# A change to a kernel

A Trainium2 kernel in raw Bass. Each change is traced through the code before it is run; then its result is given, and at the end why.

## The inputs

From the reference program:

~~~python
kernel_name = 'mk_cond_resid_d4_seqx_r4_53b054'
~~~

The reference program's inputs, by name, type and shape:

~~~text
x: float32 [8, 256, 1024]
condB_coeff: float32 [8]
condB_codebook: float32 [8]
itok_B_0_23: int32 [8]
itok_B_4_50: int32 [8]
mask_Bx4096x4096_ik1: int32 [8, 1024, 1024]
L0_cond_W: float32 [1024, 1024]
L0_cond_b: float32 [1024]
L1_cond_weight: float32 [1024, 1024]
L1_cond_scale_log: float32 [1024, 8, 1]
L1_cond_lora_A: float32 [64, 1024]
L1_cond_lora_B: float32 [1024, 64]
L2_cond_W: float32 [1024, 1024]
L2_cond_b: float32 [1024]
L2_cond_lora_As: float32 [32, 1024, 16]
L2_cond_lora_Bs: float32 [32, 16, 1024]
L3_cond_A: float32 [64, 1024, 16]
L3_cond_B: float32 [64, 16, 1024]
~~~

## The kernel

This version passes the check below. Parts that the changes do not touch are left out, as marked.

~~~python
import concourse.bass as bass
from concourse import mybir
from contextlib import ExitStack
F32 = mybir.dt.float32
F32R = mybir.dt.float32r
I32 = mybir.dt.int32
U32 = mybir.dt.uint32
ALU = mybir.AluOpType
ACT = mybir.ActivationFunctionType
AXX = mybir.AxisListType.X
class Order:
    def __init__(self, engine, sem):
# ... lines 13 to 18 left out
    def rebase(self, base):
        self.base, self.n = base, 0
def cond_resid_chain(nc, x, coeff, codebook, tok2, tok3, mask, w0, b0, w1, scale_log, lora_a, lora_b,
                     w2, b2, a2, bb2, a3, bb3, out):
    NB, T, D = x.shape
    P = 128
    KT = D // P
    R = a2.shape[2]
    RL = lora_a.shape[0]
    NBR = NB * R
    TT = T // P
    HALF = D // 2
    HT = KT // 2
    NCB = codebook.shape[0]
    NTH = NCB - 1
    EXT = D + 2 * NBR
    G = KT
    MR = 4
    L1_SCALE, L2_SCALE = 0.5, 2.0
# ... lines 38 to 50 left out
    def at(name, shape, dt, offset):
        return nc.alloc_sbuf_tensor_at(name, shape, dt, offset=offset)
    KB = 1024
    reg_p = base
    reg_ce = reg_p + 64 * KB
    reg_z1 = reg_ce + 16 * KB
# ... lines 57 to 61 left out
    Ph = at("P_hi", [P, KT, D], F32R, reg_p)
    Pl = at("P_lo", [P, KT, D], F32R, reg_p + 32 * KB)
    Ceh = at("C_hi", [P, KT, 2, NB, R], F32R, reg_ce)
    Cel = at("C_lo", [P, KT, 2, NB, R], F32R, reg_ce + 8 * KB)
# ... lines 66 to 77 stand in the diff
    gah = at("ga_hi", [P, D], F32R, reg_p + 16 * KB)
# ... lines 79 to 84 stand in the diff
    Mh = at("m_hi", [P, MR, HALF], F32R, reg_z1 + 32 * KB)
    Ml = at("m_lo", [P, MR, HALF], F32R, reg_z1 + 40 * KB)
    xTh = at("x_t_hi", [P, KT, T], F32R, reg_z1 + 48 * KB)
    xTl = at("x_t_lo", [P, KT, T], F32R, reg_z1 + 56 * KB)
    x1h = at("x1_t_hi", [P, KT, T], F32R, reg_z1 + 64 * KB)
    x1l = at("x1_t_lo", [P, KT, T], F32R, reg_z1 + 72 * KB)
    ring_i = at("mask_ring", [P, MR, D], I32, reg_ring)
    ring_f = at("merged_ring", [P, MR, D], F32, reg_ring)
# ... lines 93 to 95 left out
    w0_out = at("w0_out", [P, D], F32, reg_ring + 8 * KB)
    w0n = at("w0_nat", [P, KT, P], F32, reg_ring + 12 * KB)
    raw = at("w1_raw", [P, 2, HT, P], F32, reg_z3)
    wn = at("w1_norm", [P, 2, HT, P], F32, reg_z3 + 4 * KB)
    term_a = at("term_a", [P, HALF], F32, lo + 28 * KB)
    term_d = at("term_d", [P, HALF], F32, lo + 30 * KB)
    W1h = at("w1_hi", [P, KT, P], F32R, reg_z3 + 8 * KB)
    W1l = at("w1_lo", [P, KT, P], F32R, reg_z3 + 12 * KB)
    acc = at("acc", [P, 2, HALF], F32, reg_z3 + 16 * KB)
# ... lines 105 to 120 left out
    ident = const("ident", [P, P])
# ... lines 122 to 134 left out
    rs = const("scale_recip", [P, KT, G])
    rs_now = const("scale_recip_now", [P, KT])
    yc = const("y_col", [P, 1])
    tok = const("tokens", [P, 2, NB], I32)
    batch_off = const("batch_offset", [P, NB], I32)
    row_no = const("row_number", [P, 1], I32)
    slot_off = const("slot_offset", [P, 2, NB])
    slot_own = const("slot_own", [P, 2])
    rows = const("table_rows", [P, 2], U32)
    with ExitStack() as ctx:
        def sem(name):
            return ctx.enter_context(nc.semaphore(name))
        bank = [ctx.enter_context(nc.psum_tensor(f"bank{i}", [P, 512], F32)) for i in range(3)]
        dps = [ctx.enter_context(nc.psum_tensor(f"delta{i}", [P, D], F32)) for i in range(2)]
        bank += [dps[0][:, 0:512], dps[0][:, 512:1024], dps[1][:, 0:512], dps[1][:, 512:1024]]
        bank += [ctx.enter_context(nc.psum_tensor("bank7", [P, 512], F32))]
        s = {n: sem(n) for n in """small_in late_in lora_b_in lora_a_in w1_in0 w1_in1 a2_in b2_in a3_in b3_in w0_in w0_out_stored g_stored y_stored
# ... lines 152 to 158 stand in the diff
        w0t_in = [sem(f"w0t_in{t}") for t in range(KT)]
        mask_in = [sem(f"mask_in{t}") for t in range(MR)]
        w1_in = [s["w1_in0"], s["w1_in1"]]
        out_stored = [s["out_st0"], s["out_st1"]]
# ... lines 163 to 168 stand in the diff
            def row(v):
                return v.rearrange("(o n) -> o n", o=1)
            sp.dma_start(cb[:, :], row(codebook).broadcast_to([P, NCB])).then_inc(s["small_in"], 16)
            sp.dma_start(sc[:, :, :], scale_log.rearrange("(t p) g o -> p t (g o)", p=P)).then_inc(s["small_in"], 16)
# ... lines 173 to 178 left out
            def raw_next(g, ahead, h):
                src = w1_cols[h, bass.ds(g + ahead, 1)].rearrange("g p t c -> (g p) t c")
# ... lines 181 to 185 left out
            sp.dma_start(w0n[:, :, :], w0_cols[0]).then_inc(s["w0_in"], 16)
            sp.wait_ge(s["tok_in"], 32)
            for b in range(NB):
                slot = sp.value_load(tok[0:1, 0, b:b + 1], min_val=0, max_val=a2.shape[0] - 1)
                sp.dma_start(a2n[:, :, b, :], a2_rows[bass.ds(slot, 1)].rearrange("s p t r -> (s p) t r")).then_inc(s["a2_in"], 16)
# ... lines 191 to 195 left out
            sp.dma_start(cf[:, :], row(coeff).broadcast_to([P, NB])).then_inc(s["late_in"], 16)
            sp.dma_start(b0c[:, :], b0.rearrange("(t p) -> p t", p=P), allow_slow_non_contiguous=True).then_inc(s["late_in"], 16)
            def group(g, load_w1, load_w0):
                if load_w1:
                    for h in range(2):
                        raw_next(g, 3, h)
                if load_w0:
                    src = w0_cols[bass.ds(g + 1, 1)].rearrange("k p t c -> (k p) t c")
                    sp.wait_ge(s["w0_tr"], 2 * g + 2)
                    sp.dma_start(w0n[:, :, :], src).then_inc(s["w0_in"], 16)
                sp.wait_ge(s["w0_evac"], 2 * (g + 1))
                sp.dma_start(w0t_dram[bass.ds(g, 1)].rearrange("k p n -> (k p) n"), w0_out[:, :]).then_inc(s["w0_out_stored"], 16)
            def load_x(b):
                sp.dma_start(xn[:, :, :], x_rows[b] if isinstance(b, int) else x_rows[bass.ds(b, 1)].rearrange("b p t n -> (b p) t n")).then_inc(s["x_in"], 16)
            def load_mask(b, k):
                src = mask_rows[b, k] if isinstance(b, int) else mask_rows[bass.ds(b, 1), k].rearrange("b p n -> (b p) n")
                sp.dma_start(ring_i[:, k % MR], src).then_inc(mask_in[k % MR], 16)
            def load_w0t(k):
                sp.wait_ge(s["p_used"], KT * (G - 1) + k + 1)
                sp.dma_start(w0t[:, k], w0t_dram[k]).then_inc(w0t_in[k], 16)
            group(0, True, True)
# ... lines 217 to 222 stand in the diff
                sp.dma_start(g_dram[:, part, 0], ga[:, :].bitcast(F32)).then_inc(s["g_stored"], 16)
                sp.dma_start(g_dram[:, part, 1], a3p[:, :].bitcast(F32)).then_inc(s["g_stored"], 16)
            sp.wait_ge(s["y_stored"], 16)
# ... lines 226 to 232 stand in the diff
            load_x(0)
            group(G - 2, False, True)
            sp.wait_ge(s["eff_set"], 2 * G)
            load_mask(0, 0)
            load_mask(0, 1)
            sp.wait_ge(s["w0_out_stored"], 16 * (G - 1))
# ... lines 239 to 241 left out
            group(G - 1, False, False)
            for k in range(before_last, G - 1):
                load_w0t(k)
            sp.wait_ge(s["w0_out_stored"], 16 * G)
# ... lines 246 to 248 left out
            def store(b, t):
                for h in range(2):
                    sp.wait_ge(s["out_added"], 4 * b + 2 * t + h + 1)
                    dst = out_rows[b, t, h] if isinstance(b, int) else out_rows[bass.ds(b, 1), t, h].rearrange("b p n -> (b p) n")
                    sp.dma_start(dst, staged[:, h]).then_inc(out_stored[h], 16)
# ... lines 254 to 283 left out
        def _(pool):
# ... lines 285 to 293 left out
            nc.gpsimd.affine_select(out=own[:, :, :], in_=own[:, :, :], compare_op=ALU.is_ge, fill=0.0, base=R - 1,
                                    pattern=[[R, NB], [0, R]], channel_multiplier=-1).then_inc(s["own_set"], 1)
            nc.gpsimd.iota(batch_off[:, :], pattern=[[-R, NB]], base=0, channel_multiplier=0).then_inc(s["numbers_set"], 1)
            nc.gpsimd.iota(row_no[:, :], pattern=[[0, 1]], base=0, channel_multiplier=1).then_inc(s["numbers_set"], 1)
            pool.wait_ge(s["rows_set"], 1)
            nc.gpsimd.indirect_dma_start(b3n[:, :], None, bb3.rearrange("s r n -> (s r) n"),
                                         bass.IndirectOffsetOnAxis(rows[:, 1:2], 0)).then_inc(s["b3_in"], 16)
            nc.gpsimd.indirect_dma_start(b2n[:, :], None, bb2.rearrange("s r n -> (s r) n"),
                                         bass.IndirectOffsetOnAxis(rows[:, 0:1], 0)).then_inc(s["b2_in"], 16)
            step = Order(pool, s["pool_step"])
            def w2_eye(t):
                pool.wait_ge(w2_in[t], 16)
                blk = w2n[:, t, t * P:(t + 1) * P]
                nc.gpsimd.tensor_tensor(blk, blk, ident[:, :], ALU.add).then_inc(s["w2_eye"], 1)
            def sums(q, h):
                n = 2 * q + h
                pl = pooled[:, h]
                for i, (count, part) in enumerate(((2, term_b[:, :]), (4, term_c[:, :]), (5, term_d[:, :]), (6, term_b[:, :]))):
                    pool.wait_ge(s["terms"], 6 * n + count)
                    if i:
                        step.wait()
# ... lines 315 to 331 stand in the diff
            for t in range(5, KT):
                w2_eye(t)
            sums(0, 1)
# ... lines 335 to 357 stand in the diff
                    pool.wait_ge(s["p_ready"], 3 * G)
                    pool.wait_ge(s["p_hi"], 3 * G)
                else:
                    pool.wait_ge(s["u_done"], b)
                for j in range(4):
                    src = (Ceh if j < 3 else Cel)[:, :, :, bass.ds(b, 1), :].rearrange("p k s b r -> p k s (b r)").bitcast(F32)
                    ins = nc.gpsimd.tensor_copy(Cb[:, :, j], src)
                    ins.then_inc(s["c_ready"], 1)
            batch(0, first=True)
            with pool.Fori(1, NB) as b:
                batch(b)
        @block.scalar
        def _(act):
            for i, v in enumerate((tok2, tok3)):
                act.dma_start(tok[:, i], v.rearrange("(o n) -> o n", o=1).broadcast_to([P, NB])).then_inc(s["tok_in"], 16)
            act.wait_ge(s["small_in"], 32)
            nc.scalar.activation(sc[:, :, :], sc[:, :, :], ACT.Exp).then_inc(s["scale_set"], 1)
            def scaled(q, h, first=False):
                if h == 0:
                    if not first:
                        act.wait_ge(s["scaled"], KT * q)
                        act.wait_ge(s["scale_set"], 1)
                    nc.scalar.copy(sc_now[:, :], sc[:, :, bass.ds(q, 1)].rearrange("p t g -> p (t g)")).then_inc(s["scale_now"], 1)
                    act.wait_ge(s["scale_now"], q + 1)
                act.wait_ge(s["pool_added"], 2 * q + h + 1)
                for t in range(HT):
                    blk = pooled[:, h, t * P:(t + 1) * P]
                    nc.scalar.activation(blk, blk, ACT.Copy, scale=sc_now[:, h * HT + t:h * HT + t + 1]).then_inc(s["scaled"], 1)
            def norm(q, h, first=False):
                if h == 0:
                    if not first:
                        act.wait_ge(s["normed"], KT * q)
                    else:
                        act.wait_ge(s["recip_set"], 1)
                    nc.scalar.copy(rs_now[:, :], rs[:, :, bass.ds(q, 1)].rearrange("p t g -> p (t g)")).then_inc(s["rs_now_set"], 1)
                    act.wait_ge(s["rs_now_set"], q + 1)
                act.wait_ge(s["raw_used"], 2 * q + h + 1)
# ... lines 395 to 409 stand in the diff
                        nc.scalar.copy(dst, bank[n][:, :]).then_inc(s["p_hi"], 1)
                    else:
                        act.wait_ge(s["p_used"], KT * (g + 1))
                        dst = Ceh[:, bass.ds(g, 1)].rearrange("p k s b r -> p (k s b r)")
                        nc.scalar.copy(dst, bank[n][:, 0:2 * NBR]).then_inc(s["p_hi"], 1)
            def w0_evac(g, h, first=False):
                act.wait_ge(s["w0_tr"], 2 * g + h + 1)
                if not first:
                    act.wait_ge(s["w0_out_stored"], 16 * g)
                nc.scalar.copy(w0_out[:, h * 512:(h + 1) * 512], bank[7][:, :]).then_inc(s["w0_evac"], 1)
            def w2_hi(t):
                for h in range(2):
                    i = 2 * t + h
                    act.wait_ge(s["w2_tr"], i + 1)
                    nc.scalar.copy(Wh[:, h * HT:(h + 1) * HT, t * P:(t + 1) * P], bank[W2RING[i % 3]][:, :]).then_inc(s["w2_hi"], 1)
            def b3_set(h):
                act.wait_ge(s["b3_tr"], h + 1)
                nc.scalar.copy(b3t[:, h * HT:(h + 1) * HT, :], bank[MISC][:, :]).then_inc(s["b3_set"], 1)
            def b2_set(h):
                act.wait_ge(s["b2_tr"], h + 1)
                nc.scalar.mul(b2t[:, h * HT:(h + 1) * HT, :], bank[MISC][:, :], L2_SCALE).then_inc(s["b2_set"], 1)
# ... lines 431 to 434 left out
            for h in range(2):
                norm(0, h, first=True)
# ... lines 437 to 440 left out
            b3_set(1)
            w2_hi(3)
            b2_set(0)
            w2_hi(4)
# ... lines 445 to 491 stand in the diff
                nc.scalar.activation(ring_f[:, k % MR], ring_i[:, k % MR], ACT.Identity,
                                     bias=now[:, 1:2], scale=now[:, 0:1]).then_inc(s["s_set"], 1)
            def m_hi(b, k, first):
                act.wait_ge(s["v_set"], KT * b + k + 1)
                for h in range(2):
# ... lines 497 to 499 left out
                    nc.scalar.copy(Mh[:, n % MR], ring_f[:, k % MR, h * HALF:(h + 1) * HALF]).then_inc(s["h_set"], 1)
            def x_hi(b, parts=range(4)):
                for i in parts:
                    act.wait_ge(s["t_done"], 4 * b + i + 1)
                    nc.scalar.copy(xTh[:, 2 * i:2 * i + 2, :], bank[6 + i % 2][:, :]).then_inc(s["xt_hi"], 1)
            def batch_now(b):
                nc.scalar.copy(now[:, :], now_tab[:, bass.ds(b, 1), :].rearrange("p b c -> p (b c)")).then_inc(s["now_set"], 1)
# ... lines 507 to 549 left out
        def _(dve):
            step = Order(dve, s["dve_step"])
# ... lines 552 to 592 left out
            def add_delta(q, h, par, first=False):
                n = 2 * q + h
                if not first:
                    dve.wait_ge(s["terms"], 6 * (n - 1))
                dve.wait_ge(w1_in[h], 16 * (q + 1))
                dve.wait_ge(s["delta_done"], n + 1)
                nc.vector.tensor_tensor(wn[:, h], raw[:, h], dps[par][:, h * 512:(h + 1) * 512], ALU.add).then_inc(s["raw_used"], 1)
# ... lines 600 to 602 left out
            def terms_a(q, h, first=False, reused=True):
                n = 2 * q + h
                dve.wait_ge(s["normed"], HT * (n + 1))
                if not first:
                    dve.wait_ge(s["terms"], 6 * n)
                if reused:
                    dve.wait_ge(s["w1_ready"], n - 1)
                step.did(term(h, 0, acc[:, h]))
                step.did(term(h, 1, term_a[:, :]))
                term(h, 3, pooled[:, h]).then_inc(s["terms"], 1)
                if not first:
                    dve.wait_ge(s["pool_step"], 4 * n)
                term(h, 4, term_b[:, :]).then_inc(s["terms"], 1)
            def terms_b(q, h):
                n = 2 * q + h
                step.wait()
                nc.vector.scalar_tensor_tensor(out=acc[:, h], in0=acc[:, h], scalar=cb[:, 0:1], in1=term_a[:, :],
                                               op0=ALU.add, op1=ALU.add).then_inc(s["terms"], 1)
                term(h, 5, term_c[:, :]).then_inc(s["terms"], 1)
                term(h, 6, term_d[:, :]).then_inc(s["terms"], 1)
                dve.wait_ge(s["pool_step"], 4 * n + 1)
                term(h, 2, term_b[:, :]).then_inc(s["terms"], 1)
            def terms(q, h):
                terms_a(q, h)
                terms_b(q, h)
            def effective(q, h, par):
                dve.wait_ge(s["scaled"], HT * (2 * q + h + 1))
                dve.wait_ge(s["eye_done"], q + 1)
# ... lines 631 to 640 stand in the diff
                        hi = Ph[:, bass.ds(g, 1), cols].rearrange("p k n -> p (k n)").bitcast(F32)
                        lo_ = Pl[:, bass.ds(g, 1), cols].rearrange("p k n -> p (k n)")
                        nc.vector.tensor_tensor(lo_, bank[n][:, :], hi, ALU.subtract).then_inc(s["p_ready"], 1)
                    else:
                        hi = Ceh[:, bass.ds(g, 1)].rearrange("p k s b r -> p (k s b r)").bitcast(F32)
                        lo_ = Cel[:, bass.ds(g, 1)].rearrange("p k s b r -> p (k s b r)")
                        nc.vector.tensor_tensor(lo_, bank[n][:, 0:2 * NBR], hi, ALU.subtract).then_inc(s["p_ready"], 1)
            def w2_lo(t):
                for h in range(2):
                    i = 2 * t + h
                    dve.wait_ge(s["w2_hi"], i + 1)
                    dst = slice(h * HT, (h + 1) * HT), slice(t * P, (t + 1) * P)
                    nc.vector.tensor_tensor(Wl[:, dst[0], dst[1]], bank[W2RING[i % 3]][:, :], Wh[:, dst[0], dst[1]].bitcast(F32),
                                            ALU.subtract).then_inc(s["w2_lo"], 1)
            for h in range(2):
                add_delta(0, h, 0, first=True)
            terms_a(0, 0, first=True, reused=False)
            w2_lo(0)
            terms_b(0, 0)
            w2_lo(1)
            terms_a(0, 1, reused=False)
            w2_lo(2)
            terms_b(0, 1)
            w2_lo(3)
            w2_lo(4)
            effective(0, 0, 0)
            w2_lo(5)
            w1_lo(0, 0)
            w2_lo(6)
            for h in range(2):
                add_delta(1, h, 1)
# ... lines 672 to 689 stand in the diff
                    effective(g + 1, 0, 1 - par)
                    w1_lo(g + 1, 0)
                if quant == 2:
                    add_delta(g + 2, 1, par)
                    terms(g + 2, 0)
                if quant:
                    effective(g + 1, 1, 1 - par)
# ... lines 697 to 719 stand in the diff
            group(G - 2, 0, 1)
            def merged(b, k, first):
                if first:
                    dve.wait_ge(w0t_in[k], 16)
                dve.wait_ge(s["s_set"], KT * b + k + 1)
                nc.vector.tensor_tensor(ring_f[:, k % MR], ring_f[:, k % MR], w0t[:, k], ALU.add).then_inc(s["v_set"], 1)
# ... lines 726 to 731 left out
            def x_lo(b, parts=range(4)):
                for i in parts:
# ... lines 734 to 738 left out
            dve.wait_ge(s["p_used"], KT * (G - 1) + 5)
# ... lines 740 to 783 left out
        def _(pe):
            mm = nc.tensor.matmul
            pe.wait_ge(s["ident_set"], 1)
            pe.wait_ge(s["lora_b_in"], 16)
            for h in range(2):
                for t in range(HT):
                    ins = nc.tensor.transpose(bank[5 + h][0:RL, t * P:(t + 1) * P], lbn[:, h * HT + t, :], ident[:, :])
                ins.then_inc(s["lbt_tr"], 1)
            def delta(q, par, first=False):
                for h in range(2):
                    if first:
                        pe.wait_ge(s["lbt_set"], h + 1)
                    else:
                        pe.wait_ge(s["eff_set"], 2 * (q - 2) + h + 1)
                    for t in range(HT):
                        k = h * HT + t
                        ins = mm(dps[par][:, k * P:(k + 1) * P], lbt[:, k * P:(k + 1) * P], la[:, bass.ds(q * P, P)],
                                 start=(t == 0), stop=True, skip_group_check=True)
                    ins.then_inc(s["delta_done"], 1)
            def eye(q, par):
                pe.wait_ge(s["raw_used"], 2 * (q + 1))
# ... lines 805 to 815 stand in the diff
            delta(0, 0, first=True)
            def w2_transpose(t):
                pe.wait_ge(s["w2_eye"], t + 1)
                for h in range(2):
                    i = 2 * t + h
                    if i >= 3:
                        pe.wait_ge(s["w2_lo"], i - 2)
                    for j in range(HT):
                        k = h * HT + j
                        ins = nc.tensor.transpose(bank[W2RING[i % 3]][:, j * P:(j + 1) * P], w2n[:, t, k * P:(k + 1) * P], ident[:, :])
                    ins.then_inc(s["w2_tr"], 1)
            def b3_transpose(h):
# ... lines 828 to 831 left out
                for t in range(HT):
                    k = h * HT + t
                    ins = nc.tensor.transpose(bank[MISC][:, t * P:(t + 1) * P], b3n[:, k * P:(k + 1) * P], ident[:, :])
                ins.then_inc(s["b3_tr"], 1)
            def b2_transpose(h):
# ... lines 837 to 841 left out
                for t in range(HT):
                    k = h * HT + t
                    ins = nc.tensor.transpose(bank[MISC][:, t * P:(t + 1) * P], b2n[:, k * P:(k + 1) * P], ident[:, :])
                ins.then_inc(s["b2_tr"], 1)
            def v_part(k):
                h, j = k // HT, k % HT
                for t in range(KT):
                    ins = mm(bank[VBANK[h]][:, j * P:(j + 1) * P], w2n[:, t, k * P:(k + 1) * P], b3t[:, t],
                             start=(t == 0 and j == 0), stop=(t == KT - 1), skip_group_check=True)
                if j == HT - 1:
                    ins.then_inc(s["v_done"], 1)
            w2_transpose(0)
            w2_transpose(1)
            eye(0, 0)
            b3_transpose(0)
            w2_transpose(2)
            b3_transpose(1)
            delta(1, 1, first=True)
            w2_transpose(3)
            b2_transpose(0)
# ... lines 862 to 876 stand in the diff
            pe.wait_ge(s["b2c_in"], 16)
            for k in range(KT):
# ... lines 879 to 887 stand in the diff
                    for t in range(HT):
                        ins = nc.tensor.transpose(bank[MISC][:, t * P:(t + 1) * P], a3n[:, h * HT + t].rearrange("p b r -> p (b r)"), ident[:, :])
                    ins.then_inc(s["a3_tr"], 1)
                for h in range(2):
                    if h == 0:
                        pe.wait_ge(s["a3_set"], 2)
                        pe.wait_ge(s["b3b2_set"], 1)
                    else:
                        pe.wait_ge(s["gsum_set"], 1)
                    mm(bank[MISC][:, :], b3b2[:, :], a3t[:, h * 512:(h + 1) * 512], start=True, stop=True).then_inc(s["ga_done"], 1)
            def x_transpose(b, i):
# ... lines 899 to 902 left out
                for j in range(2):
                    for t in range(TT):
                        k = 2 * i + j
# ... lines 906 to 954 stand in the diff
                for k in range(KT):
                    for o in range(KT):
                        h = o // HT
# ... lines 958 to 966 left out
                        dst = bank[o // 2][:, (o % 2) * T:(o % 2 + 1) * T]
                        cols = slice((o % HT) * P, (o % HT + 1) * P)
                        mh, ml = Mh[:, n % MR, cols], Ml[:, n % MR, cols]
                        mm(dst, mh, xTh[:, k], start=(k == 0 and o % 2 == 0), stop=False, skip_group_check=True)
                        mm(dst, mh, xTl[:, k], start=False, stop=False, skip_group_check=True)
                        ins = mm(dst, ml, xTh[:, k], start=False, stop=(k == KT - 1), skip_group_check=True)
                        if o % HT == HT - 1:
                            ins.then_inc(s["m_used"], 1)
                        elif k == KT - 1 and o % 2 == 1:
                            ins.then_inc(s["l0_done"], 1)
            def main(b, t, h, ks, first=False):
                o = bank[4 + h][:, :]
                toks = slice(t * P, (t + 1) * P)
                cols = slice(h * HALF, (h + 1) * HALF)
# ... lines 981 to 988 left out
            def rank(b):
                pe.wait_ge(s["c_ready"], 4 * (b + 1))
                for k in range(KT):
                    ck = Cb[:, k].rearrange("p j s r -> p (j s r)")
                    mm(bank[6][:, 0:T], ck, x1h[:, k], start=(k == 0), stop=False)
                    ins = mm(bank[6][:, 0:T], ck, x1l[:, k], start=False, stop=(k == KT - 1))
# ... lines 995 to 1053 left out
~~~

## The check

Each version is built for the chip and then run in the instruction-level simulator with its race detector on. The run must end, and the outputs must be finite and agree with the reference within bounds. A version can fail by a data race, a semaphore race, a deadlock, NaN or inf, wrong values, a read of memory that it has not written, or a refusal by the build. The simulator fills memory that was never written with NaN and refuses most reads of bytes that still belong to an earlier tile.

## Change 1, to the kernel above

~~~diff
--- before.py
+++ after.py
@@ -66,12 +66,12 @@
     w2n = at("w2_nat", [P, KT, D], F32, reg_p)
     lo = reg_p + 32 * KB
     b3n = at("b3_nat", [P, D], F32, lo)
-    b3t = at("b3_t", [P, KT, NBR], F32, lo + 4 * KB)
-    b2n = at("b2_nat", [P, D], F32, lo + 8 * KB)
-    b2t = at("b2_t", [P, KT, NBR], F32, lo + 12 * KB)
+    b3t = at("b3_t", [P, KT, NBR], F32, lo + 12 * KB)
+    b2n = at("b2_nat", [P, D], F32, lo + 24 * KB)
+    b2t = at("b2_t", [P, KT, NBR], F32, lo + 8 * KB)
     a3n = at("a3_nat", [P, KT, NB, R], F32, lo + 16 * KB)
     a3t = at("a3_t", [P, D], F32, lo + 20 * KB)
-    a2n = at("a2_nat", [P, KT, NB, R], F32, lo + 24 * KB)
+    a2n = at("a2_nat", [P, KT, NB, R], F32, lo + 4 * KB)
     lbn = at("lb_nat", [P, KT, RL], F32, lo + 28 * KB)
     own = at("own_batch", [P, NB, R], F32, reg_z3 + 20 * KB)
     b3b2 = at("b3_b2_t", [P, NBR], F32, reg_z3 + 20 * KB + 512)
@@ -79,6 +79,8 @@
     gal = at("ga_lo", [P, D], F32R, reg_p + 20 * KB)
     a3h = at("a3_hi", [P, D], F32R, reg_p + 24 * KB)
     a3l = at("a3_lo", [P, D], F32R, reg_p + 28 * KB)
+    W1h_early = at("w1_hi_early", [P, KT, P], F32R, reg_ce + 4 * KB)
+    W1l_early = at("w1_lo_early", [P, KT, P], F32R, reg_ce + 12 * KB)
     Wh = at("w2_hi", [P, KT, EXT], F32R, reg_z1)
     Wl = at("w2_lo", [P, KT, EXT], F32R, reg_z1 + 40 * KB)
     w0t = at("w0_t", [P, KT, D], F32, reg_z1)
@@ -152,7 +154,7 @@
             ub_in b2row_in x_in g_in recip_set tok_in b2c_in numbers_set rows_set ident_set ident_zero own_a own_b own_set ub_zero
             lbt_tr lbt_set w2_tr w2_hi w2_lo b3_tr b3_set b2_tr b2_set v_done v_hi v_lo bb_done a3_tr a3_set ga_done w2_eye ab_hi ab_lo b3b2_set y_set gsum_set scale_set cb_set coef_set ga_hi ga_lo
             delta_done raw_used eye_done rs_now_set normed terms pool_added scaled acc_ready eff_set w1_hi_set w1_ready
-            p_used p_done p_hi p_ready w0_eye w0_tr w0_evac dve_step pool_step act_step
+            p_used p_done p_hi p_ready w0_tr w0_evac dve_step pool_step act_step
             s_set v_set h_set m_ready m_used l0_done x1_hi x1_ready t_done xt_hi xt_ready u_done u_hi u_ready c_ready
             out_done out_added out_st0 out_st1 lora_pad now_set scale_now""".split()}
         w2_in = [sem(f"w2_in{t}") for t in range(KT)]
@@ -163,6 +165,14 @@
         block = ctx.enter_context(nc.Block())
         W2RING = [0, 1, 2]
         VBANK = [7, 2]
+        def w1_split(q):
+            return (W1h_early, W1l_early) if q in (0, 2) else (W1h, W1l)
+        def w1_free(q, h):
+            if q < 2:
+                return 0
+            if q < 4:
+                return KT * (q - 2) + (h + 1) * HT
+            return KT * (q - 1) + (h + 1) * HT
         MISC = 7
         @block.sync
         def _(sp):
@@ -217,6 +227,7 @@
             sp.wait_ge(s["y_set"], 1)
             sp.dma_start(y_dram.rearrange("b (r o) -> (b r) o", o=1), yc[:, :]).then_inc(s["y_stored"], 16)
             group(1, True, True)
+            group(2, True, True)
             sp.wait_ge(s["ga_hi"], 2)
             sp.wait_ge(s["ga_lo"], 2)
             for part, (ga, a3p) in enumerate(((gah, a3h), (gal, a3l))):
@@ -226,7 +237,7 @@
             sp.wait_ge(s["ub_zero"], 1)
             for q in range(3):
                 sp.dma_start(now_tab[q * 32 + R:q * 32 + 2 * R, :, 2], y_dram.rearrange("b r -> r b"), allow_slow_non_contiguous=True).then_inc(s["ub_in"], 16)
-            with sp.Fori(2, G - 3) as g:
+            for g in range(3, G - 3):
                 group(g, True, True)
             group(G - 3, False, True)
             sp.wait_ge(s["terms"], 6 * 2 * G)
@@ -315,17 +326,11 @@
                     step.did(nc.gpsimd.tensor_tensor(pl, pl, part, ALU.add))
                 step.wait()
                 nc.gpsimd.tensor_tensor(pl, pl, acc[:, h], ALU.add).then_inc(s["pool_added"], 1)
-            def w0_diag(g):
-                pool.wait_ge(s["w0_in"], 16 * g + 16)
-                blk = w0n[:, bass.ds(g, 1), :].rearrange("p k c -> p (k c)")
-                nc.gpsimd.tensor_tensor(blk, blk, ident[:, :], ALU.add).then_inc(s["w0_eye"], 1)
             def group(g, quant):
                 if quant:
                     sums(g + 1, 1)
                 if quant == 2:
                     sums(g + 2, 0)
-                if quant:
-                    w0_diag(g + 1)
             for t in range(5):
                 w2_eye(t)
             sums(0, 0)
@@ -335,23 +340,15 @@
             pool.wait_ge(s["ab_hi"], 1)
             nc.gpsimd.tensor_tensor(Wl[:, :, D:D + NBR], a2n[:, :, :, :].rearrange("p t b r -> p t (b r)"), Wh[:, :, D:D + NBR].bitcast(F32),
                                     ALU.subtract).then_inc(s["ab_lo"], 1)
-            w0_diag(0)
             sums(1, 0)
             group(0, 2)
+            group(1, 2)
             pool.wait_ge(s["ga_hi"], 1)
             nc.gpsimd.tensor_tensor(a3l[:, :], a3t[:, :], a3h[:, :].bitcast(F32), ALU.subtract).then_inc(s["ga_lo"], 1)
             pool.wait_ge(s["ga_hi"], 2)
             nc.gpsimd.tensor_tensor(gal[:, :], b2n[:, :], gah[:, :].bitcast(F32), ALU.subtract).then_inc(s["ga_lo"], 1)
-            group(1, 2)
-            per = 2 * 2 * 4
-            pairs = (G - 2) // 2
-            start = step.n
-            with pool.Fori(1, pairs) as j:
-                step.rebase(start + j * per - per)
-                group(2 * j, 2)
-                group(2 * j + 1, 2)
-                assert step.n == per
-            step.rebase(start + (pairs - 1) * per)
+            for g in range(2, G - 2):
+                group(g, 2)
             group(G - 2, 1)
             def batch(b, first=False):
                 if first:
@@ -395,15 +392,16 @@
                 for t in range(HT):
                     blk = wn[:, h, t]
                     nc.scalar.activation(blk, blk, ACT.Copy, scale=rs_now[:, h * HT + t:h * HT + t + 1]).then_inc(s["normed"], 1)
-            def w1_hi(q, h, first=False):
+            def w1_hi(q, h):
                 act.wait_ge(s["eff_set"], 2 * q + h + 1)
-                if not first:
-                    act.wait_ge(s["p_used"], KT * (q - 1) + (h + 1) * HT)
-                nc.scalar.copy(W1h[:, h * HT:(h + 1) * HT, :], acc[:, h]).then_inc(s["w1_hi_set"], 1)
-            def p_hi(g, stored=False):
-                if stored:
+                if w1_free(q, h):
+                    act.wait_ge(s["p_used"], w1_free(q, h))
+                dst = w1_split(q)[0][:, h * HT:(h + 1) * HT, :]
+                nc.scalar.copy(dst, acc[:, h]).then_inc(s["w1_hi_set"], 1)
+            def p_hi(g, parts=range(3)):
+                if g == HT:
                     act.wait_ge(s["g_stored"], 64)
-                for n in range(3):
+                for n in parts:
                     if n < 2:
                         act.wait_ge(s["p_done"], 2 * g + n + 1)
                         dst = Ph[:, bass.ds(g, 1), n * 512:(n + 1) * 512].rearrange("p k n -> p (k n)")
@@ -445,47 +443,68 @@
             scaled(0, 0, first=True)
             b2_set(1)
             w2_hi(5)
-            w1_hi(0, 0, first=True)
+            w1_hi(0, 0)
             w2_hi(6)
             scaled(0, 1, first=True)
             w2_hi(7)
             norm(1, 0)
-            w1_hi(0, 1, first=True)
+            w1_hi(0, 1)
             norm(1, 1)
             act.wait_ge(s["a2_in"], 16 * NB)
             nc.scalar.copy(Wh[:, :, D:D + NBR], a2n[:, :, :, :]).then_inc(s["ab_hi"], 1)
-            for h in range(2):
+            def v_hi(h):
                 act.wait_ge(s["v_done"], h + 1)
                 nc.scalar.copy(Wh[:, h * HT:(h + 1) * HT, D + NBR:EXT], bank[VBANK[h]][:, :]).then_inc(s["v_hi"], 1)
-            def group(g, quant, first=False, stored=False, tables=False):
+            def a3_set(h):
+                act.wait_ge(s["a3_tr"], h + 1)
+                nc.scalar.copy(a3t[:, h * 512:(h + 1) * 512], bank[MISC][:, :]).then_inc(s["a3_set"], 1)
+            scaled(1, 0)
+            norm(2, 0)
+            w1_hi(1, 0)
+            norm(2, 1)
+            scaled(1, 1)
+            w1_hi(1, 1)
+            v_hi(0)
+            scaled(2, 0)
+            v_hi(1)
+            norm(3, 0)
+            w1_hi(2, 0)
+            p_hi(0, range(2))
+            w0_evac(0, 0, first=True)
+            p_hi(0, range(2, 3))
+            norm(3, 1)
+            w0_evac(0, 1, first=True)
+            scaled(2, 1)
+            w0_evac(1, 0)
+            w1_hi(2, 1)
+            w0_evac(1, 1)
+            p_hi(1)
+            a3_set(0)
+            def group(g, quant, tables=False):
                 if quant:
                     scaled(g + 1, 0)
-                w0_evac(g, 0, first)
+                if tables:
+                    a3_set(1)
+                    act.wait_ge(s["a3_set"], 2)
+                    nc.scalar.copy(a3h[:, :], a3t[:, :]).then_inc(s["ga_hi"], 1)
+                w0_evac(g, 0)
                 if quant == 2:
                     norm(g + 2, 0)
                 if quant:
                     w1_hi(g + 1, 0)
                 if quant == 2:
                     norm(g + 2, 1)
+                if tables:
+                    act.wait_ge(s["gsum_set"], 2)
+                    nc.scalar.copy(gah[:, :], b2n[:, :]).then_inc(s["ga_hi"], 1)
                 if quant:
                     scaled(g + 1, 1)
-                w0_evac(g, 1, first)
-                p_hi(g, stored)
-                if tables:
-                    for h in range(2):
-                        act.wait_ge(s["a3_tr"], h + 1)
-                        nc.scalar.copy(a3t[:, h * 512:(h + 1) * 512], bank[MISC][:, :]).then_inc(s["a3_set"], 1)
+                w0_evac(g, 1)
+                p_hi(g)
                 if quant:
                     w1_hi(g + 1, 1)
-            group(0, 2, first=True, tables=True)
-            act.wait_ge(s["a3_set"], 2)
-            nc.scalar.copy(a3h[:, :], a3t[:, :]).then_inc(s["ga_hi"], 1)
-            act.wait_ge(s["gsum_set"], 2)
-            nc.scalar.copy(gah[:, :], b2n[:, :]).then_inc(s["ga_hi"], 1)
-            group(1, 2)
-            with act.Fori(1, (G - 2) // 2) as j:
-                group(2 * j, 2, stored=True)
-                group(2 * j + 1, 2)
+            for g in range(2, G - 2):
+                group(g, 2, tables=(g == 2))
             group(G - 2, 1)
             def signs(b, k):
                 act.wait_ge(mask_in[k % MR], 16 * (2 * b + k // MR + 1))
@@ -631,10 +650,13 @@
                 nc.vector.tensor_tensor(acc[:, h], pooled[:, h], dps[par][:, h * 512:(h + 1) * 512], ALU.add).then_inc(s["eff_set"], 1)
             def w1_lo(q, h):
                 dve.wait_ge(s["w1_hi_set"], 2 * q + h + 1)
-                nc.vector.tensor_tensor(W1l[:, h * HT:(h + 1) * HT, :], acc[:, h], W1h[:, h * HT:(h + 1) * HT, :].bitcast(F32),
+                hi, lo_ = w1_split(q)
+                nc.vector.tensor_tensor(lo_[:, h * HT:(h + 1) * HT, :], acc[:, h], hi[:, h * HT:(h + 1) * HT, :].bitcast(F32),
                                         ALU.subtract).then_inc(s["w1_ready"], 1)
-            def p_lo(g):
-                for n in range(3):
+            def p_lo(g, parts=range(3)):
+                if g == HT:
+                    dve.wait_ge(s["ga_lo"], 2)
+                for n in parts:
                     dve.wait_ge(s["p_hi"], 3 * g + n + 1)
                     if n < 2:
                         cols = slice(n * 512, (n + 1) * 512)
@@ -672,18 +694,47 @@
             effective(0, 1, 0)
             w2_lo(7)
             w1_lo(0, 1)
-            terms_a(1, 0)
-            for h in range(2):
+            def v_lo(h):
                 dve.wait_ge(s["v_hi"], h + 1)
                 dst = Wl[:, h * HT:(h + 1) * HT, D + NBR:EXT]
                 nc.vector.tensor_tensor(dst, bank[VBANK[h]][:, :], Wh[:, h * HT:(h + 1) * HT, D + NBR:EXT].bitcast(F32), ALU.subtract).then_inc(s["v_lo"], 1)
+            terms(1, 0)
+            terms(1, 1)
+            add_delta(2, 0, 0)
+            effective(1, 0, 1)
+            w1_lo(1, 0)
+            add_delta(2, 1, 0)
+            terms(2, 0)
+            effective(1, 1, 1)
+            w1_lo(1, 1)
+            v_lo(0)
+            terms(2, 1)
+            v_lo(1)
+            add_delta(3, 0, 1)
+            effective(2, 0, 0)
+            w1_lo(2, 0)
+            add_delta(3, 1, 1)
+            p_lo(0, range(2))
             dve.wait_ge(s["bb_done"], 1)
             nc.vector.tensor_tensor(b3b2[:, :], bank[MISC][:, 0:NBR], own[:, :, :].rearrange("p b r -> p (b r)"), ALU.mult).then_inc(s["b3b2_set"], 1)
             nc.vector.tensor_copy(yc[:, :], bank[MISC][:, NBR:NBR + 1]).then_inc(s["y_set"], 1)
-            terms_b(1, 0)
-            def group(g, par, quant):
+            terms_a(3, 0)
+            p_lo(0, range(2, 3))
+            terms_b(3, 0)
+            effective(2, 1, 0)
+            w1_lo(2, 1)
+            p_lo(1)
+            def gsum(h):
+                dve.wait_ge(s["ga_done"], h + 1)
+                cols = slice(h * 512, (h + 1) * 512)
+                nc.vector.scalar_tensor_tensor(out=b2n[:, cols], in0=b2n[:, cols], scalar=L2_SCALE, in1=bank[MISC][:, :],
+                                               op0=ALU.mult, op1=ALU.add).then_inc(s["gsum_set"], 1)
+            def group(g, par, quant, tables=False):
                 if quant:
                     terms(g + 1, 1)
+                if tables:
+                    for h in range(2):
+                        gsum(h)
                 if quant == 2:
                     add_delta(g + 2, 0, par)
                 if quant:
@@ -697,23 +748,8 @@
                 p_lo(g)
                 if quant:
                     w1_lo(g + 1, 1)
-            group(0, 0, 2)
-            for h in range(2):
-                dve.wait_ge(s["ga_done"], h + 1)
-                cols = slice(h * 512, (h + 1) * 512)
-                nc.vector.scalar_tensor_tensor(out=b2n[:, cols], in0=b2n[:, cols], scalar=L2_SCALE, in1=bank[MISC][:, :],
-                                               op0=ALU.mult, op1=ALU.add).then_inc(s["gsum_set"], 1)
-            group(1, 1, 2)
-            dve.wait_ge(s["ga_lo"], 2)
-            per = 2 * 2 * 2
-            pairs = (G - 2) // 2
-            start = step.n
-            with dve.Fori(1, pairs) as j:
-                step.rebase(start + j * per - per)
-                group(2 * j, 0, 2)
-                group(2 * j + 1, 1, 2)
-                assert step.n == per, step.n
-            step.rebase(start + (pairs - 1) * per)
+            for g in range(2, G - 2):
+                group(g, g % 2, 2, tables=(g == 2))
             dve.wait_ge(s["late_in"], 32)
             nc.vector.tensor_scalar(now_tab[:, :, 0], cf[:, :], 2.0, None, ALU.mult).then_inc(s["coef_set"], 1)
             nc.vector.tensor_scalar(now_tab[:, :, 1], cf[:, :], -1.0, None, ALU.mult).then_inc(s["coef_set"], 1)
@@ -805,11 +841,13 @@
                 mm(dps[par][:, bass.ds(q * P, P)], ident[:, :], ident[:, :], start=False, stop=True, skip_group_check=True).then_inc(s["eye_done"], 1)
             def w0_transpose(g, h, first=False):
                 if h == 0:
-                    pe.wait_ge(s["w0_eye"], g + 1)
+                    pe.wait_ge(s["w0_in"], 16 * (g + 1))
                 if not (first and h == 0):
                     pe.wait_ge(s["w0_evac"], 2 * g + h)
                 for j in range(HT):
                     ins = nc.tensor.transpose(bank[7][:, j * P:(j + 1) * P], w0n[:, h * HT + j, :], ident[:, :])
+                if g // HT == h:
+                    ins = mm(bank[7][:, (g % HT) * P:(g % HT + 1) * P], ident[:, :], ident[:, :], start=False, stop=True, skip_group_check=True)
                 ins.then_inc(s["w0_tr"], 1)
             pe.wait_ge(s["lora_pad"], 2)
             pe.wait_ge(s["lora_a_in"], 16)
@@ -862,15 +900,32 @@
             w2_transpose(4)
             b2_transpose(1)
             w2_transpose(5)
-            pe.wait_ge(s["w2_eye"], KT)
+            w2_transpose(6)
+            w2_transpose(7)
+            eye(1, 1)
+            delta(2, 0)
+            COLS = [(0, 512), (512, 1024), (1024, EXT)]
+            def comp(n, t, hi, lo_):
+                c0, c1 = COLS[n]
+                o = bank[n][:, 0:c1 - c0]
+                mm(o, hi[:, t], Wh[:, t, c0:c1], start=(t == 0), stop=False)
+                mm(o, hi[:, t], Wl[:, t, c0:c1], start=False, stop=False)
+                ins = mm(o, lo_[:, t], Wh[:, t, c0:c1], start=False, stop=(t == KT - 1))
+                if n == 2:
+                    ins.then_inc(s["p_used"], 1)
+                elif t == KT - 1:
+                    ins.then_inc(s["p_done"], 1)
+            pe.wait_ge(s["w2_lo"], 2 * KT)
+            for n in range(2):
+                for t in range(KT):
+                    if n == 0 and t % HT == 0:
+                        pe.wait_ge(s["w1_ready"], t // HT + 1)
+                    comp(n, t, *w1_split(0))
             pe.wait_ge(s["b2_set"], 2)
-            v_part(0)
-            w2_transpose(6)
-            v_part(1)
-            w2_transpose(7)
-            for k in range(2, HT):
+            for k in range(HT):
                 v_part(k)
-            pe.wait_ge(s["w2_lo"], 15)
+            eye(2, 0)
+            delta(3, 1)
             for k in range(HT, KT):
                 v_part(k)
             pe.wait_ge(s["v_lo"], 1)
@@ -879,9 +934,13 @@
                 mm(bank[MISC][:, 0:NBR], b3t[:, k], b2t[:, k], start=(k == 0), stop=(k == KT - 1), skip_group_check=True)
                 ins = mm(bank[MISC][:, NBR:NBR + 1], b3t[:, k], b2c[:, k:k + 1], start=False, stop=(k == KT - 1), skip_group_check=True)
             ins.then_inc(s["bb_done"], 1)
+            pe.wait_ge(s["v_lo"], 2)
+            pe.wait_ge(s["ab_lo"], 1)
+            for t in range(KT):
+                comp(2, t, *w1_split(0))
             def tables():
                 pe.wait_ge(s["a3_in"], 16 * NB)
-                pe.wait_ge(s["w0_evac"], 2)
+                pe.wait_ge(s["w0_evac"], 4)
                 for h in range(2):
                     if h == 1:
                         pe.wait_ge(s["a3_set"], 1)
@@ -906,49 +965,43 @@
                         c0 = j * T + t * P
                         ins = nc.tensor.transpose(bank[6 + i % 2][:, c0:c0 + P], xn[:, t, k * P:(k + 1) * P], ident[:, :])
                 ins.then_inc(s["t_done"], 1)
-            COLS = [(0, 512), (512, 1024), (1024, EXT)]
-            def group(g, par, quant, first=False, second=False, last=False):
+            def group(g, par, quant, last=False):
                 if quant:
                     eye(g + 1, 1 - par)
                 if quant == 2:
                     delta(g + 2, par)
-                if first:
-                    pe.wait_ge(s["w2_lo"], 2 * KT)
                 for t in range(KT):
                     if t % HT == 0:
                         pe.wait_ge(s["w1_ready"], 2 * g + t // HT + 1)
                     if t in (2, 5):
-                        if first and t == 2:
-                            pe.wait_ge(s["b3b2_set"], 1)
-                            pe.wait_ge(s["y_set"], 1)
-                        if second and t == 2:
+                        if g == 2 and t == 2:
                             pe.wait_ge(s["gsum_set"], 2)
-                        w0_transpose(g, t // HT, first)
+                        w0_transpose(g, t // HT)
                     if last and t >= 6:
                         pe.wait_ge(s["eff_set"], 2 * G)
                         if t == 7:
                             pe.wait_ge(s["w0_evac"], 2 * G)
                         x_transpose(0, t - 6)
-                    for n, (c0, c1) in enumerate(COLS):
-                        if t == 0 and first and n == 2:
-                            pe.wait_ge(s["v_lo"], 2)
-                            pe.wait_ge(s["ab_lo"], 1)
-                        if t == 0 and not first:
+                    for n in range(3):
+                        if t == 0:
                             pe.wait_ge(s["p_ready"], 3 * (g - 1) + n + 1)
-                        o = bank[n][:, 0:c1 - c0]
-                        mm(o, W1h[:, t], Wh[:, t, c0:c1], start=(t == 0), stop=False)
-                        mm(o, W1h[:, t], Wl[:, t, c0:c1], start=False, stop=False)
-                        ins = mm(o, W1l[:, t], Wh[:, t, c0:c1], start=False, stop=(t == KT - 1))
-                        if n == 2:
-                            ins.then_inc(s["p_used"], 1)
-                        elif t == KT - 1:
-                            ins.then_inc(s["p_done"], 1)
-            group(0, 0, 2, first=True)
+                        comp(n, t, *w1_split(g))
+            pe.wait_ge(s["b3b2_set"], 1)
+            pe.wait_ge(s["y_set"], 1)
+            w0_transpose(0, 0, first=True)
+            for t in range(KT):
+                if t % HT == 0:
+                    pe.wait_ge(s["w1_ready"], 2 + t // HT + 1)
+                if t in (1, 3, 6):
+                    n = (t + 1) // 2
+                    w0_transpose(n // 2, n % 2)
+                for n in range(3):
+                    if t == 0:
+                        pe.wait_ge(s["p_ready"], n + 1)
+                    comp(n, t, *w1_split(1))
             tables()
-            group(1, 1, 2, second=True)
-            with pe.Fori(1, (G - 2) // 2) as j:
-                group(2 * j, 0, 2)
-                group(2 * j + 1, 1, 2)
+            for g in range(2, G - 2):
+                group(g, g % 2, 2)
             group(G - 2, 0, 1)
             group(G - 1, 1, 0, last=True)
             def layer0(b, first=False):
~~~

### Trace

1. The diff in order.
 - Offsets: `b3t` to lo+12 KB, `b2n` to lo+24, `b2t` to lo+8, `a2n` to lo+4. New `W1h_early` at reg_ce+4 KB, `W1l_early` at reg_ce+12 KB.
 - Semaphores: `w0_eye` goes. New `w1_split` and `w1_free`.
 - SP: `group(2)` before the `ga_hi`/`ga_lo` waits; a Python loop over 3..G-4.
 - Pool: `w0_diag` goes; `group(1, 2)` moves ahead of the `ga_hi` waits; unrolled loop.
 - ACT: `w1_hi`, `p_hi` in parts, new prologue for groups 0 and 1, tables inside `group(2)`.
 - DVE: split W1, `p_lo` in parts with a `ga_lo` wait at g == HT, new prologue, `gsum` inside `group(2)`.
 - PE: `w0_transpose` adds an identity matmul; groups 0 and 1 written out with `comp`; `tables()` between groups 1 and 2.

2. Shapes. `HALF` is 512 from the 512-wide halves, so D = 1024 and KT = G = 8. `a3n` rearranged to `(b r)` feeds a 128-wide transpose, so NBR = 128 and EXT = 1280. The third column range is 256 wide, inside one bank.

3. Offsets: do the moved tables overlap? In KB from `lo`: b3n 0-4, a2n 4-8, b2t 8-12, b3t 12-16, a3n 16-20, a3t 20-24, b2n 24-28, lbn 28-30. They are disjoint. `Pl[g]` takes lo+4g. `Pl[1]` lands on `a2n`, last read by Pool for `ab_lo`; PE waits `ab_lo` 1 before group 0's third range, hence before group 1. `Pl[2]` and `Pl[3]` land on `b2t` and `b3t`, last read by the `bb_done` matmuls, earlier on PE. `Pl[5]` and `Pl[6]` land on `a3t` and `b2n`; `dve.wait_ge(s["ga_lo"], 2)` at g = 4 covers both. Closed.

4. `Ph[0]` lies on `w2n[:, 0]`, and PE now runs `comp` for ranges 0 and 1 before `v_part` reads `w2n`. Could `p_hi(0, range(2))` overwrite weights still needed? ACT runs `v_hi(1)` first, which waits `v_done` 2, given by the last matmul of the last `v_part`. The Trainium skill states that matmuls complete in program order, so all those reads are over. Closed.

5. Early W1 buffers. They cover `Ceh[4..7]` and `Cel[4..7]` (1 KB per g), written from group 4 on, after group 2's last read. Reuse: q = 2 waits `p_used` 4(h+1), from group 0; its third range runs last, so the other ranges are finished. q = 3 waits 8 + 4(h+1), group 1. q = 4 waits 24 + 4(h+1), group 3, the previous user of `W1h`. Each matches. Whatever else stands in reg_ce would be in unprinted lines.

6. Banks. `comp` 0 and 1 use banks 0 and 1 after `w2_lo` 16. `v_part` uses 7 and 2, after `b2_set` 2 and `w2_lo` 16. Range 2 takes bank 2 after `v_lo` 2. `w0_transpose(0, 0)` takes bank 7 after `b3b2_set` and `y_set`. `tables()` waits `w0_evac` 4. No bank has two engines at once here.

7. `w0_transpose` puts the identity on the diagonal with `mm(..., start=False)` after four transposes into bank 7. Do the written bits of the diagonal block survive later transposes of the same bank? If each transpose clears the bank's bits, block g % 4 < 3 would be overwritten rather than added to. The transpose's flag is not printed, so this stays open as possible wrong values.

8. SP. `group(2)` issues raw for q = 5 after `raw_used` from `add_delta(4)`, then waits `w0_tr` 6 and `w0_evac` 6. All come from group 2 on the other engines, so SP depends on that group advancing.

9. Pool's sequence of `sums`, with n = 2q + h: `sums(0, 0)`, `sums(0, 1)`, `sums(1, 0)`, then `group(0, 2)` = `sums(1, 1)`, `sums(2, 0)`, then `group(1, 2)` = `sums(2, 1)`, `sums(3, 0)`. That is n = 0 to 6. Each makes four `step.did` increments (the old `per = 2 * 2 * 4` for four sums agrees), so `pool_step` stands at 28. Pool then issues `wait_ge(s["ga_hi"], 1)` and, after `a3l`, `wait_ge(s["ga_hi"], 2)`. Only afterwards does `group(2, 2)` begin with `sums(3, 1)`, n = 7.

10. Who gives `ga_hi`? ACT's `group(2, tables=True)`: `scaled(3, 0)` needs `pool_added` 7, which Pool has given; `a3_set(1)` follows; `a3h` raises `ga_hi` to 1. After `w0_evac(2, 0)`, `norm(4, 0)`, `w1_hi(3, 0)` and `norm(4, 1)` comes `act.wait_ge(s["gsum_set"], 2)`, and only then the `gah` copy that gives 2. (`norm(4, ·)` itself needs `add_delta(4, ·)`, also later on DVE.)

11. Who gives `gsum_set`? DVE's `group(2, 0, 2, tables=True)` runs `terms(g + 1, 1)` = `terms(3, 1)` first, then `gsum(0)` and `gsum(1)`. Was `terms(3, 1)` done earlier? The prologue ends with `terms_a(3, 0)`, `p_lo(0, range(2, 3))`, `terms_b(3, 0)`, `effective(2, 1, 0)`, `w1_lo(2, 1)`, `p_lo(1)`; no (3, 1).

12. `terms(3, 1)` by hand, n = 7. `terms_a` waits `normed` 32 (from `norm(3, 1)`, issued in ACT's prologue) and `pool_step` 28, both met. `terms_b` then has `dve.wait_ge(s["pool_step"], 4 * n + 1)`, which is 29, before `term(h, 2, term_b[:, :])`. The 29th increment is the first step of `sums(3, 1)`.

13. The ring is complete. DVE waits for `pool_step` 29, which lies behind Pool's `ga_hi` 2 wait. `ga_hi` 2 lies behind ACT's `gsum_set` 2 wait, and `gsum` lies behind DVE's `pool_step` wait. Can another instruction raise `pool_step`? The printed `step.did` calls on Pool are all in `sums`; `w2_eye`, `ab_lo` and `ga_lo` have their own semaphores. Each queue is in order, so no schedule passes.

14. Control on the old order: Pool waited for `ga_hi` after `sums(2, 0)`, and DVE ran `gsum` after group 0, whose last terms were `terms(2, 0)`, n = 4, needing `pool_step` 17. `sums(2, 0)` stood before Pool's wait, so no ring existed. The new DVE placement sits one half behind Pool's wait.

15. Weighing. The ring of step 13 holds on every schedule, in group 2, before any output. The identity question of step 7 would show only in final values, which are not reached. The early reuse of `w2n`, W1 and the banks is closed by its waits. The forecast is a hang with DVE, Pool and ACT waiting on one another.

Verdict before the run: it deadlocks (chance of passing: 3 in 100).

### Result

The version deadlocked.

~~~text
DeadlockException: Deadlock detected!
simulate(): machine quiescent with 45 timeline(s) still parked — deadlock:
  core 0 I-1138: parked on SemWait { wait: SyncWait { sync_type: semaphore, id: 172, ant_name: Some("w0_tr"), wait_mode: sem_ge_imm, wait_value: Some(5), wait_reg: None }, receive_overhead_ns: 4 }
  core 0 I-1959: parked on SemWait { wait: SyncWait { sync_type: semaphore, id: 175, ant_name: Some("pool_step"), wait_mode: sem_ge_imm, wait_value: Some(29), wait_reg: None }, receive_overhead_ns: 7 }
  core 0 I-2990: parked on SemWait { wait: SyncWait { sync_type: semaphore, id: 150, ant_name: Some("gsum_set"), wait_mode: sem_ge_imm, wait_value: Some(1), wait_reg: None }, receive_overhead_ns: 29 }
[cut]
~~~

## Trying a fix

Steps 9 to 13 found this ring. The message puts DVE at `pool_step` 29, PE at `gsum_set` 1 in `tables()`, and ACT at `w0_tr` 5, before its own `gsum_set` wait. Pool's row is cut. Pool must run `sums(3, 1)` before its `ga_hi` waits.

~~~diff
--- before.py
+++ after.py
@@ -344,9 +344,10 @@
             group(0, 2)
             group(1, 2)
+            group(2, 2)
             pool.wait_ge(s["ga_hi"], 1)
             nc.gpsimd.tensor_tensor(a3l[:, :], a3t[:, :], a3h[:, :].bitcast(F32), ALU.subtract).then_inc(s["ga_lo"], 1)
             pool.wait_ge(s["ga_hi"], 2)
             nc.gpsimd.tensor_tensor(gal[:, :], b2n[:, :], gah[:, :].bitcast(F32), ALU.subtract).then_inc(s["ga_lo"], 1)
-            for g in range(2, G - 2):
+            for g in range(3, G - 2):
                 group(g, 2)
             group(G - 2, 1)
~~~

`sums(3, 1)` now gives `pool_step` 29, so `terms(3, 1)` ends and `gsum` follows. `sums(4, 0)` needs `terms(4, 0)`, which waits for nothing from `ga_lo`; SP, `p_hi(4)` and `p_lo(4)` need the tables only afterwards. All sums keep their order and count. The remaining risk is wrong values from the identity matmul of step 7, whose written bits this deadlock may have hidden. Chance of passing: 66 in 100.

The patched version gave wrong values.

~~~text
output 0 (8, 256, 1024): relative error 9.630e-02 (under 2e-2 is asked for); farthest at (2, 195, 504): 11.919312477111816 for 18.41498374938965
~~~

### A second try, on top of the first

The run ends, so the ring is gone; it had hidden wrong values, 9.630e-02 against 2e-2. They fit step 7. `w0_transpose` puts four transposes into bank 7, then adds the identity with `start=False` to block `g % HT`. The Trainium skill's PSUM page says a first matmul's flag clears the written bits of the whole bank, leaving data. If each transpose sets it, which is likely from this result, only the last block has its bits set. For `g % HT` of 0, 1 or 2 the added identity matmul therefore replaces the transposed block. Six of eight diagonal blocks of W0 are lost. A repair must write the diagonal block last, directly before the addition. A plain matmul against `ident` with `start=True` gives the same transpose and sets the bits, as `delta` does before `eye`.

~~~diff
--- before.py
+++ after.py
@@ -847,6 +847,8 @@
                     pe.wait_ge(s["w0_evac"], 2 * g + h)
                 for j in range(HT):
-                    ins = nc.tensor.transpose(bank[7][:, j * P:(j + 1) * P], w0n[:, h * HT + j, :], ident[:, :])
+                    if h * HT + j != g:
+                        ins = nc.tensor.transpose(bank[7][:, j * P:(j + 1) * P], w0n[:, h * HT + j, :], ident[:, :])
                 if g // HT == h:
+                    mm(bank[7][:, (g % HT) * P:(g % HT + 1) * P], w0n[:, g, :], ident[:, :], start=True, stop=True, skip_group_check=True)
                     ins = mm(bank[7][:, (g % HT) * P:(g % HT + 1) * P], ident[:, :], ident[:, :], start=False, stop=True, skip_group_check=True)
                 ins.then_inc(s["w0_tr"], 1)
~~~

The diagonal block's bits are now set directly before the identity is added, whatever flag the transposes carry. `start=True` clears bits and leaves the other three blocks' data. The last instruction still raises `w0_tr` once per half, so the counts of ACT and SP stand. A product with the identity keeps the values well within the bound. The risk is another source of the wrong values, for which no printed line gives a sign. Chance of passing: 88 in 100.

The patched version passed the check.

The patched version passes (not run on a chip), with both hunks that the runs called for. The run does not show the printed transposes' flag, nor that a plain matmul was needed rather than a reordered transpose. The first cause's "Pool must run `sums(3, 1)` before its `ga_hi` waits" is too strong: only the `ga_hi` 2 wait closes the ring. `group(2, 2)` also puts `sums(4, 0)` ahead of both subtractions, which the ring did not call for. The second try's "A repair must write the diagonal block last" is too strong as well: it is enough that the identity is added directly after that block is written, since a later flagged write to the other blocks clears bits and leaves the data.

## Why change 1 failed

Each engine takes its own stream in order; the code's waits then decide the hang. Before the change every sum whose steps DVE's terms ahead of `gsum` wait for stood in Pool's stream before its `ga_hi` waits, so no wait lay behind its own result. The Trainium skill's page on debugging hangs names an unsatisfiable set of semaphore waits as a cause of kernel hangs, so a chip would hang too (not run).

The second fault lies in the written bits. A matmul without the first-matmul flag adds where the bit is set and overwrites where it is clear, and one with the flag clears the bits of the whole bank on the quadrants it writes. An addition to a block must therefore come before any later flagged write to that bank on the same quadrants. Before the change Pool added the identity to `w0n` in SBUF through `w0_diag`, where no such bit counts. That the transposes carry the flag is likely: the wrong values and their cure bear it out, but no printed line shows it.

The trace in hindsight. The forecast was right for the first run, and steps 9 to 13 decided it: 28 increments given, 29 wanted.

The ring of step 13 holds in program order, but the machine stopped sooner on two engines: ACT at `w0_tr` 5 rather than at `gsum_set` 2, and PE, which step 15 leaves out of the ring, at `gsum_set` 1.

Step 8's "after `raw_used`" rests on left-out lines.

Step 7's doubt was sound.

To carry over. When prologue groups are written out and a table step moves into a later group, count each engine's step semaphore up to its new wait, and check that no increment wanted before the table step is queued behind a wait for that step's result. When an addition moves from SBUF into a PSUM bank, check that no write between the block and its addition clears the bank's written bits.
